# Semaphore credits for the cross-image waits, and one PSUM bank per strip in the second binary convolution

A Trainium2 kernel in raw Bass, reviewed for correctness before it was run.

## The reference

~~~python
import numpy as np
import jax
import jax.numpy as jnp
def _softmax(x, axis=-1):
    return jax.nn.softmax(x, axis=axis)
def _gelu(x):
    return jax.nn.gelu(x, approximate=True)
def _silu(x):
    return jax.nn.silu(x)
def _sigmoid(x):
    return jax.nn.sigmoid(x)
def _layernorm(x, axis=-1, eps=1e-5):
    m = jnp.mean(x, axis=axis, keepdims=True)
    v = jnp.var(x, axis=axis, keepdims=True)
    return (x - m) / jnp.sqrt(v + eps)
def _scatter_add(tgt, idx, src, axis=0):
    return tgt.at[idx].add(src)
def _segment_sum(src, seg, n):
    return jax.ops.segment_sum(src, seg, n)
kernel_name = 'mk_conv_seq_d2_conv_nchw128_335c05'
def setup_inputs(seed: int = 0):
    np.random.seed(seed)
    _w = jnp.asarray
    def _rec_inputs():
        import jax
        import jax.numpy as jnp
        _gk = jax.random.key(seed)
        x = -0.0002023 + 1 * jax.random.normal(jax.random.fold_in(_gk, 1), (16, 128, 56, 56), jnp.float32)
        return x
    x = _rec_inputs()
    def _L0_conv_setup():
        import jax, jax.numpy as jnp
        import numpy as np
        B, C, H, W = (16, 128, 56, 56)
        QK, HEADS, NWIN, TOPK, MLPR = (128, 4, 7, 4, 3)
        HD_Q, HD_V = (QK // HEADS, C // HEADS)
        WH, WW = (H // NWIN, W // NWIN)
        P2, W2 = (NWIN * NWIN, WH * WW)
        SCALE = QK ** (-0.5)
        def _dwconv(x, w, b):
            y = jax.lax.conv_general_dilated(x, w, (1, 1), 'SAME', feature_group_count=x.shape[1], dimension_numbers=('NCHW', 'OIHW', 'NCHW'))
            return y + b[None, :, None, None]
        def _ln(x, g, b):
            m = x.mean(-1, keepdims=True)
            v = ((x - m) ** 2).mean(-1, keepdims=True)
            return (x - m) * jax.lax.rsqrt(v + 1e-06) * g + b
        def _win(t):
            b, _, _, c = t.shape
            return t.reshape(b, NWIN, WH, NWIN, WW, c).transpose(0, 1, 3, 2, 4, 5).reshape(b, P2, WH, WW, c)
        def _unwin(t):
            b, c = (t.shape[0], t.shape[-1])
            return t.reshape(b, NWIN, NWIN, WH, WW, c).transpose(0, 1, 3, 2, 4, 5).reshape(b, H, W, c)
        key = jax.random.key(seed)
        ks = jax.random.split(key, 8)
        p = lambda k, sh: (0.02 * jax.random.normal(k, sh)).astype(jnp.float32)
        return {'x': jax.random.normal(ks[0], (B, C, H, W), dtype=jnp.float32), 'pos_w': p(ks[1], (C, 1, 3, 3)), 'pos_b': jnp.zeros((C,), jnp.float32), 'ln1_g': jnp.ones((C,), jnp.float32), 'ln1_b': jnp.zeros((C,), jnp.float32), 'qkv_w': p(ks[2], (C, 2 * QK + C)), 'qkv_b': jnp.zeros((2 * QK + C,), jnp.float32), 'lepe_w': p(ks[3], (C, 1, 5, 5)), 'lepe_b': jnp.zeros((C,), jnp.float32), 'wo_w': p(ks[4], (C, C)), 'wo_b': jnp.zeros((C,), jnp.float32), 'ln2_g': jnp.ones((C,), jnp.float32), 'ln2_b': jnp.zeros((C,), jnp.float32), 'mlp_w1': p(ks[5], (C, MLPR * C)), 'mlp_b1': jnp.zeros((MLPR * C,), jnp.float32), 'mlp_w2': p(ks[6], (MLPR * C, C)), 'mlp_b2': jnp.zeros((C,), jnp.float32)}
    _L0_conv_all = _L0_conv_setup()
    _L0_conv_in = {k: v for k, v in _L0_conv_all.items() if k in ('pos_w', 'pos_b', 'ln1_g', 'ln1_b', 'qkv_w', 'qkv_b', 'lepe_w', 'lepe_b', 'wo_w', 'wo_b', 'ln2_g', 'ln2_b', 'mlp_w1', 'mlp_b1', 'mlp_w2', 'mlp_b2', )}
    del _L0_conv_all
    def _L1_conv_setup():
        import jax, jax.numpy as jnp
        import numpy as np
        from jax import lax
        EPS = 1e-05
        def _conv3x3(x, w):
            return lax.conv_general_dilated(x, w, window_strides=(1, 1), padding=((1, 1), (1, 1)), dimension_numbers=('NCHW', 'OIHW', 'NCHW'))
        def _batchnorm(y, gamma, beta):
            mean = jnp.mean(y, axis=(0, 2, 3), keepdims=True)
            var = jnp.var(y, axis=(0, 2, 3), keepdims=True)
            inv = lax.rsqrt(var + EPS)
            return (y - mean) * inv * gamma[None, :, None, None] + beta[None, :, None, None]
        key = jax.random.key(seed)
        k1, k2, k3 = jax.random.split(key, 3)
        N, C, H, W = (32, 128, 56, 56)
        x = jax.random.normal(k1, (N, C, H, W), dtype=jnp.float32)
        w1 = jax.random.normal(k2, (C, C, 3, 3), dtype=jnp.float32) * 0.05
        w2 = jax.random.normal(k3, (C, C, 3, 3), dtype=jnp.float32) * 0.05
        gamma1 = jnp.ones((C,), jnp.float32)
        beta1 = jnp.zeros((C,), jnp.float32)
        gamma2 = jnp.ones((C,), jnp.float32)
        beta2 = jnp.zeros((C,), jnp.float32)
        return {'x': x, 'w1': w1, 'gamma1': gamma1, 'beta1': beta1, 'w2': w2, 'gamma2': gamma2, 'beta2': beta2}
    _L1_conv_all = _L1_conv_setup()
    _L1_conv_in = {k: v for k, v in _L1_conv_all.items() if k in ('w1', 'gamma1', 'beta1', 'w2', 'gamma2', 'beta2', )}
    del _L1_conv_all
    return {
        "x": x,
        "L0_conv_pos_w": _L0_conv_in["pos_w"],
        "L0_conv_pos_b": _L0_conv_in["pos_b"],
        "L0_conv_ln1_g": _L0_conv_in["ln1_g"],
        "L0_conv_ln1_b": _L0_conv_in["ln1_b"],
        "L0_conv_qkv_w": _L0_conv_in["qkv_w"],
        "L0_conv_qkv_b": _L0_conv_in["qkv_b"],
        "L0_conv_lepe_w": _L0_conv_in["lepe_w"],
        "L0_conv_lepe_b": _L0_conv_in["lepe_b"],
        "L0_conv_wo_w": _L0_conv_in["wo_w"],
        "L0_conv_wo_b": _L0_conv_in["wo_b"],
        "L0_conv_ln2_g": _L0_conv_in["ln2_g"],
        "L0_conv_ln2_b": _L0_conv_in["ln2_b"],
        "L0_conv_mlp_w1": _L0_conv_in["mlp_w1"],
        "L0_conv_mlp_b1": _L0_conv_in["mlp_b1"],
        "L0_conv_mlp_w2": _L0_conv_in["mlp_w2"],
        "L0_conv_mlp_b2": _L0_conv_in["mlp_b2"],
        "L1_conv_w1": _L1_conv_in["w1"],
        "L1_conv_gamma1": _L1_conv_in["gamma1"],
        "L1_conv_beta1": _L1_conv_in["beta1"],
        "L1_conv_w2": _L1_conv_in["w2"],
        "L1_conv_gamma2": _L1_conv_in["gamma2"],
        "L1_conv_beta2": _L1_conv_in["beta2"],
    }
def reference(x, L0_conv_pos_w, L0_conv_pos_b, L0_conv_ln1_g, L0_conv_ln1_b, L0_conv_qkv_w, L0_conv_qkv_b, L0_conv_lepe_w, L0_conv_lepe_b, L0_conv_wo_w, L0_conv_wo_b, L0_conv_ln2_g, L0_conv_ln2_b, L0_conv_mlp_w1, L0_conv_mlp_b1, L0_conv_mlp_w2, L0_conv_mlp_b2, L1_conv_w1, L1_conv_gamma1, L1_conv_beta1, L1_conv_w2, L1_conv_gamma2, L1_conv_beta2):
    import jax
    import jax.numpy as jnp
    def _L0_conv_ref(x, pos_w, pos_b, ln1_g, ln1_b, qkv_w, qkv_b, lepe_w, lepe_b, wo_w, wo_b, ln2_g, ln2_b, mlp_w1, mlp_b1, mlp_w2, mlp_b2):
        import jax, jax.numpy as jnp
        import numpy as np
        B, C, H, W = (16, 128, 56, 56)
        QK, HEADS, NWIN, TOPK, MLPR = (128, 4, 7, 4, 3)
        HD_Q, HD_V = (QK // HEADS, C // HEADS)
        WH, WW = (H // NWIN, W // NWIN)
        P2, W2 = (NWIN * NWIN, WH * WW)
        SCALE = QK ** (-0.5)
        def _dwconv(x, w, b):
            y = jax.lax.conv_general_dilated(x, w, (1, 1), 'SAME', feature_group_count=x.shape[1], dimension_numbers=('NCHW', 'OIHW', 'NCHW'))
            return y + b[None, :, None, None]
        def _ln(x, g, b):
            m = x.mean(-1, keepdims=True)
            v = ((x - m) ** 2).mean(-1, keepdims=True)
            return (x - m) * jax.lax.rsqrt(v + 1e-06) * g + b
        def _win(t):
            b, _, _, c = t.shape
            return t.reshape(b, NWIN, WH, NWIN, WW, c).transpose(0, 1, 3, 2, 4, 5).reshape(b, P2, WH, WW, c)
        def _unwin(t):
            b, c = (t.shape[0], t.shape[-1])
            return t.reshape(b, NWIN, NWIN, WH, WW, c).transpose(0, 1, 3, 2, 4, 5).reshape(b, H, W, c)
        x = x + _dwconv(x, pos_w, pos_b)
        xh = x.transpose(0, 2, 3, 1)
        y = _ln(xh, ln1_g, ln1_b)
        qkv = y @ qkv_w + qkv_b
        q, kv = (qkv[..., :QK], qkv[..., QK:])
        qw, kvw = (_win(q), _win(kv))
        q_win = jax.lax.stop_gradient(qw.mean((2, 3)))
        k_win = jax.lax.stop_gradient(kvw[..., :QK].mean((2, 3)))
        logits = jnp.einsum('bpc,bqc->bpq', q_win * SCALE, k_win)
        _, idx = jax.lax.top_k(logits, TOPK)
        kv_pix = kvw.reshape(B, P2, W2, QK + C)
        kv_sel = jax.vmap(lambda t, i: t[i])(kv_pix, idx)
        k_sel = kv_sel[..., :QK].reshape(B, P2, TOPK * W2, HEADS, HD_Q)
        v_sel = kv_sel[..., QK:].reshape(B, P2, TOPK * W2, HEADS, HD_V)
        q_pix = qw.reshape(B, P2, W2, HEADS, HD_Q)
        att = jnp.einsum('bpqhd,bpkhd->bphqk', q_pix * SCALE, k_sel)
        att = jax.nn.softmax(att, axis=-1)
        o = jnp.einsum('bphqk,bpkhd->bpqhd', att, v_sel).reshape(B, P2, W2, C)
        o = _unwin(o)
        v_img = kv[..., QK:].transpose(0, 3, 1, 2)
        lepe = _dwconv(v_img, lepe_w, lepe_b).transpose(0, 2, 3, 1)
        o = (o + lepe) @ wo_w + wo_b
        xh = xh + o
        z = _ln(xh, ln2_g, ln2_b)
        z = jax.nn.gelu(z @ mlp_w1 + mlp_b1, approximate=False) @ mlp_w2 + mlp_b2
        xh = xh + z
        return xh.transpose(0, 3, 1, 2)
    def _L1_conv_ref(x, w1, gamma1, beta1, w2, gamma2, beta2):
        import jax, jax.numpy as jnp
        import numpy as np
        from jax import lax
        EPS = 1e-05
        def _conv3x3(x, w):
            return lax.conv_general_dilated(x, w, window_strides=(1, 1), padding=((1, 1), (1, 1)), dimension_numbers=('NCHW', 'OIHW', 'NCHW'))
        def _batchnorm(y, gamma, beta):
            mean = jnp.mean(y, axis=(0, 2, 3), keepdims=True)
            var = jnp.var(y, axis=(0, 2, 3), keepdims=True)
            inv = lax.rsqrt(var + EPS)
            return (y - mean) * inv * gamma[None, :, None, None] + beta[None, :, None, None]
        w1b = w1 + lax.stop_gradient(jnp.sign(w1) - w1)
        w2b = w2 + lax.stop_gradient(jnp.sign(w2) - w2)
        out = jax.nn.relu(_batchnorm(_conv3x3(x, w1b), gamma1, beta1))
        out = _batchnorm(_conv3x3(out, w2b), gamma2, beta2)
        out = out + x
        return jax.nn.relu(out)
    def _gn(v, G=32, eps=1e-5):
        B_, C_, H_, W_ = v.shape
        g = v.reshape(B_, G, C_ // G, H_, W_)
        m = jnp.mean(g, axis=(2, 3, 4), keepdims=True)
        s = jnp.var(g, axis=(2, 3, 4), keepdims=True)
        return ((g - m) / jnp.sqrt(s + eps)).reshape(v.shape)
    def _ln_c(v, eps=1e-6):
        m = jnp.mean(v, axis=1, keepdims=True)
        s = jnp.var(v, axis=1, keepdims=True)
        return (v - m) / jnp.sqrt(s + eps)
    def _ln_t(v, eps=1e-5):
        m = jnp.mean(v, axis=-1, keepdims=True)
        s = jnp.var(v, axis=-1, keepdims=True)
        return (v - m) / jnp.sqrt(s + eps)
    def _to_tokens(v):
        B_, C_, H_, W_ = v.shape
        return v.reshape(B_, C_, H_ * W_).transpose(0, 2, 1)
    def _from_tokens(t, like):
        B_, C_, H_, W_ = like.shape
        return t.transpose(0, 2, 1).reshape(B_, C_, H_, W_)
    x = _L0_conv_ref(x, L0_conv_pos_w, L0_conv_pos_b, L0_conv_ln1_g, L0_conv_ln1_b, L0_conv_qkv_w, L0_conv_qkv_b, L0_conv_lepe_w, L0_conv_lepe_b, L0_conv_wo_w, L0_conv_wo_b, L0_conv_ln2_g, L0_conv_ln2_b, L0_conv_mlp_w1, L0_conv_mlp_b1, L0_conv_mlp_w2, L0_conv_mlp_b2)
    x = _L1_conv_ref(x, L1_conv_w1, L1_conv_gamma1, L1_conv_beta1, L1_conv_w2, L1_conv_gamma2, L1_conv_beta2)
    return x
_drawn_inputs = setup_inputs
def setup_inputs(seed=0):
    import zlib
    import numpy as np
    out = dict(_drawn_inputs(seed))
    spreads = {'L0_conv_pos_b': (0.0, 0.1),
     'L0_conv_ln1_g': (1.0, 0.6),
     'L0_conv_ln1_b': (0.0, 0.8),
     'L0_conv_qkv_b': (0.0, 0.443),
     'L0_conv_lepe_b': (0.0, 0.455),
     'L0_conv_wo_b': (0.0, 0.1),
     'L0_conv_ln2_g': (1.0, 0.6),
     'L0_conv_ln2_b': (0.0, 2.0),
     'L0_conv_mlp_b1': (0.0, 0.526),
     'L0_conv_mlp_b2': (0.0, 0.1),
     'L1_conv_gamma1': (1.0, 0.2),
     'L1_conv_beta1': (0.0, 0.1),
     'L1_conv_gamma2': (1.0, 0.2),
     'L1_conv_beta2': (0.0, 0.1)}
    factors = {'L0_conv_qkv_w': 7.085, 'L0_conv_lepe_w': 8.0}
    for name, (base, spread) in spreads.items():
        noise = np.random.default_rng([zlib.crc32(name.encode()), seed]).standard_normal(out[name].shape)
        drawn = base * np.exp(spread * noise) if base else spread * noise
        out[name] = jnp.asarray(drawn.astype(out[name].dtype))
    for name, factor in factors.items():
        out[name] = (out[name] * factor).astype(out[name].dtype)
    return out
~~~

## The kernel before

This version passed the check below.

Parts that the change does not touch are left out, as marked.

~~~python
from contextlib import ExitStack
import numpy as np
import concourse.bass as bass
from concourse import mybir
F32 = mybir.dt.float32
F32R = mybir.dt.float32r
U32 = mybir.dt.uint32
ALU = mybir.AluOpType
ACT = mybir.ActivationFunctionType
AX = mybir.AxisListType
P = 128
H = W = 56
PIX = H * W
NWIN = 7
WIN = 8
WPIX = WIN * WIN
NW = NWIN * NWIN
STRIP = WIN * W
HEADS, HD = 4, 32
TOPK = 4
KEYS = TOPK * WPIX
PAIR = 2 * WPIX
HID = 3
SCALE = float(P) ** -0.5
LN_EPS = 1e-6
BN_EPS = 1e-5
LT = 112
NLT = PIX // LT
LPS = STRIP // LT
SHIFTS = [(0, 0), (0, 2), (0, 3), (1, 0)]
PLACES = [(0, 0), (0, 1), (1, 0), (1, 2), (2, 1), (3, 0), (3, 2), (4, 1)]
NS, NP = len(SHIFTS), len(PLACES)
VW = W + 4
VROWS = H + 6
RLEN = (WIN + 4) * VW
CW = W + 2
TAPS3 = [(dy, dx) for dy in (-1, 0, 1) for dx in (-1, 0, 1)]
VEC = {}
# ... lines 39 to 44 left out
NVEC = _n
# ... lines 46 to 58 left out
def build(nc, x, vec, wqkv, wo, w1, w2, cw1, cw2, eye, centre, eye4, out, nb, dump=None):
    x3_dram = nc.dram_tensor("x3_scratch", [nb, P, PIX], F32).ap()
    y1_dram = nc.dram_tensor("y1_scratch", [nb, P, PIX], F32).ap()
    y2_dram = nc.dram_tensor("y2_scratch", [nb, P, PIX], F32).ap()
    with ExitStack() as ctx:
        def sb(name, shape, dt=F32):
            return ctx.enter_context(nc.sbuf_tensor(name, shape, dt))
        def sem(name):
            return ctx.enter_context(nc.semaphore(name))
        ps = ctx.enter_context(nc.psum_tensor("ps", [P, 8, 512], F32))
# ... lines 69 to 84 left out
        pos_centre = bias[:, 7:8]
        def v_(name, i=0):
            return vec_sb[:, VEC[name] + i:VEC[name] + i + 1]
        arena = sb("arena", [P, 6 * PIX])
# ... lines 89 to 129 left out
        S = {n: sem(n) for n in (
# ... lines 131 to 145 left out
        SLOT_STRIPS = (4, 3)
# ... lines 147 to 150 left out
        def image_loop(e, body):
            if nb > 1:
                with e.Fori(0, nb - 1) as b:
                    body(b, False)
            body(nb - 1, True)
        def window_rows(e, step):
            with e.Fori(0, NWIN // 2) as t:
                for half in range(2):
                    for j in range(NWIN):
                        step(2 * t + half, half, j, False)
            for j in range(NWIN):
                step(NWIN - 1, 0, j, True)
        @block.sync
        def _(e):
# ... lines 165 to 171 left out
            def image(b, last):
# ... lines 173 to 176 left out
                e.dma_start(key_off[0:1, :], top_off[:, :]).then_inc(S["offsets_placed"], 16)
                e.wait_ge(S["v_kept"], b * NWIN + NWIN)
                for s in range(NWIN):
                    if s >= 2:
                        e.wait_ge(S["lepe_made"], b * NWIN + s - 1)
                    for k, (sy, sx) in enumerate(SHIFTS):
                        for g in range(HEADS):
                            at = WIN * s * VW + sy * VW + sx
                            e.dma_start(shifted[HD * k:HD * k + HD, s % 2, g, :],
                                        vpad[HD * g:HD * g + HD, at:at + RLEN]).then_inc(S[f"shifted{s % 2}"], 16)
                e.wait_ge(S["x3_done"], b * NWIN + NWIN)
                e.dma_start(x3_dram[bass.ds(b, 1)].rearrange("a p n -> (a p) n"), x2).then_inc(S["x3_stored"], 16)
                e.wait_ge(S["conv_kept"], b * NWIN + NWIN)
                e.dma_start(y1_dram[bass.ds(b, 1)].rearrange("a p n -> (a p) n"), xc).then_inc(S["y1_stored"], 16)
            image_loop(e, image)
            def part_b(b, i):
                yin, yout = arena[:, i * PIX:(i + 1) * PIX], arena[:, (2 + i) * PIX:(3 + i) * PIX]
                return yin, yout
            e.wait_ge(S["hidden_made"], 3 * NWIN * nb)
            e.dma_start(xhat[:, 0:9 * P], cw2).then_inc(S["signs2_loaded"], 16)
            e.wait_ge(S["y1_stored"], 16 * nb)
            e.wait_ge(S["x3_stored"], 16 * nb)
            for i in range(2):
                e.dma_start(arena[:, i * PIX:(i + 1) * PIX], y1_dram[i]).then_inc(S[f"b_loaded{i}"], 16)
            half = nb // 2
            def store_b(t, i):
                e.wait_ge(S["b_kept"], t * 2 * NWIN + (i + 1) * NWIN)
                e.dma_start(y2_dram[bass.ds(t * 2 + i, 1)].rearrange("a p n -> (a p) n"),
                            arena[:, (2 + i) * PIX:(3 + i) * PIX]).then_inc(S[f"b_stored{i}"], 16)
            def load_b(t, i):
                e.wait_ge(S["b_lo"], t * 2 * NWIN + (i + 1) * NWIN)
                e.dma_start(arena[:, i * PIX:(i + 1) * PIX],
                            y1_dram[bass.ds(t * 2 + i + 2, 1)].rearrange("a p n -> (a p) n")
                            ).then_inc(S[f"b_loaded{i}"], 16)
            if half > 1:
                with e.Fori(0, half - 1) as t:
                    for i in range(2):
                        load_b(t, i)
                        store_b(t, i)
            for i in range(2):
                store_b(half - 1, i)
            for i in range(2):
                e.wait_ge(S[f"b_stored{i}"], 16 * half)
            e.wait_ge(S["b_stats"], NWIN * nb)
            def load_c(t, i):
                e.dma_start(arena[:, 2 * i * PIX:(2 * i + 1) * PIX],
                            y2_dram[bass.ds(t * 2 + i, 1)].rearrange("a p n -> (a p) n")).then_inc(S[f"c_loaded{i}"], 16)
                e.dma_start(arena[:, (2 * i + 1) * PIX:(2 * i + 2) * PIX],
                            x3_dram[bass.ds(t * 2 + i, 1)].rearrange("a p n -> (a p) n")).then_inc(S[f"c_loaded{i}"], 16)
            def store_c(t, i):
                e.wait_ge(S["c_relu"], t * 2 + i + 1)
                e.dma_start(out[bass.ds(t * 2 + i, 1)].rearrange("a p n -> (a p) n"),
                            arena[:, 2 * i * PIX:(2 * i + 1) * PIX]).then_inc(S[f"c_stored{i}"], 16)
            for i in range(2):
                load_c(0, i)
            if half > 1:
                with e.Fori(0, half - 1) as t:
                    for i in range(2):
                        store_c(t, i)
                        e.wait_ge(S[f"c_stored{i}"], 16 * t + 16)
                        load_c(t + 1, i)
            for i in range(2):
                store_c(half - 1, i)
            for i in range(2):
                e.wait_ge(S[f"c_stored{i}"], 16 * half)
        @block.tensor
        def _(e):
            e.wait_ge(S["setup_loaded"], 144)
            for c in range(3):
                e.matmul(ps[:, 0, c:c + 1], wqkv_sb[:, c * P:(c + 1) * P], v_("ln1_b"), start=True, stop=True)
            for c in range(HID):
                mm = e.matmul(ps[:, 0, 3 + c:4 + c], w1_sb[:, c * P:(c + 1) * P], v_("ln2_b"), start=True, stop=True)
            mm.then_inc(S["setup_pe"], 1)
            def layer_norm(b, n, src):
                lb, off = 2 * NWIN, n * NWIN
                for s in range(NWIN):
                    if s >= 3:
                        e.wait_ge(S["squares"], b * lb + off + s - 2)
                    mm = e.matmul(ps[:, 5 + s % 3, 0:STRIP], centre_sb[:, :], src[:, s * STRIP:(s + 1) * STRIP],
                                  start=True, stop=True)
                    mm.then_inc(S["centred"], 1)
                    if s:
                        var_cols(b, n, s - 1)
# ... lines 260 to 263 left out
                for s in range(NWIN):
                    if s >= 2:
                        e.wait_ge(S["normed"], b * lb + off + s - 1)
                    for i in range(LPS):
                        k = LPS * s + i
                        mm = e.matmul(ps[:, 3 + s % 2, i * LT:(i + 1) * LT],
                                      eye_sb[0:NLT, k:k + 1].to_broadcast([NLT, P]), rstd_t[:, :],
                                      start=True, stop=True)
                    mm.then_inc(S["rstd_spread"], 1)
            def var_cols(b, n, s):
                e.wait_ge(S["squares"], b * 2 * NWIN + n * NWIN + s + 1)
                for i in range(LPS):
                    k = LPS * s + i
                    mm = e.matmul(ps[0:LT, 2, k:k + 1], sq[:, s % 2, i * LT:(i + 1) * LT], mean_col[:, :],
                                  start=True, stop=True)
                mm.then_inc(S["variances"], 1)
            def q_project(b, r):
                e.matmul(ps[:, 5, 0:STRIP], wqkv_sb[:, 0:P],
                         xhat[:, bass.ds(r * STRIP, STRIP)], start=True, stop=True).then_inc(S["q_made"], 1)
            regs = [e.alloc_register(f"pe_key{i}") for i in range(TOPK)]
            def scores(b, w, half, j, queries=None):
                e.load(regs, key_off[0:1, bass.ds(w * TOPK, TOPK)])
                at = [e.snap(r, min_val=0, max_val=(NW - 1) * WPIX) for r in regs]
                if queries is not None:
                    e.wait_ge(S["q_kept"], queries)
                for p in range(2):
                    for i in range(TOPK):
                        mm = e.matmul(ps[:, (half * NWIN + j) % 2, p * KEYS + i * WPIX:p * KEYS + (i + 1) * WPIX],
                                      q_sb[:, half, j, 2 * p:2 * p + 2, :].rearrange("p h q -> p (h q)"),
                                      k_sb[:, bass.ds(at[i], WPIX)], start=True, stop=True)
                mm.then_inc(S["scores_made"], 1)
            def image(b, last):
                e.wait_ge(S["pos_done"], b * 9 + 9)
                layer_norm(b, 0, x1)
                e.wait_ge(S["normed"], b * 2 * NWIN + NWIN)
                for s in range(NWIN):
                    xs = xhat[:, s * STRIP:(s + 1) * STRIP]
                    e.wait_ge(S["k_kept"], b * NWIN + s)
                    e.matmul(ps[:, 6, 0:STRIP], wqkv_sb[:, P:2 * P], xs, start=True, stop=True).then_inc(S["k_made"], 1)
                    e.wait_ge(S["v_kept"], b * NWIN + s)
                    e.matmul(ps[:, 7, 0:STRIP], wqkv_sb[:, 2 * P:3 * P], xs, start=True, stop=True).then_inc(S["v_made"], 1)
                    e.wait_ge(S["vt_kept"], b * 2 * NWIN + 2 * s)
                    for j in range(NWIN):
                        w = xhat[:, s * STRIP + j * WPIX:s * STRIP + (j + 1) * WPIX]
                        for o in (0, WPIX):
                            mm = e.matmul(ps[o:o + WPIX, j // 4, (j % 4) * P:(j % 4 + 1) * P], w,
                                          wqkv_sb[:, 2 * P:3 * P], start=True, stop=True)
                    mm.then_inc(S["vt_made"], 1)
                e.wait_ge(S["win_sums"], b + 1)
                e.matmul(ps[:, 2, 0:NW], wqkv_sb[:, 0:P], win_sum[:, :], start=True, stop=True)
                e.matmul(ps[:, 2, NW:2 * NW], wqkv_sb[:, P:2 * P], win_sum[:, :], start=True,
                         stop=True).then_inc(S["win_qk_made"], 1)
                e.wait_ge(S["win_qk_kept"], b * 2 + 2)
                e.matmul(ps[0:NW, 2, 128:128 + NW], qk_win[:, 0, :], qk_win[:, 1, :], start=True,
                         stop=True).then_inc(S["logits_made"], 1)
                q_project(b, 0)
                e.wait_ge(S["k_kept"], b * NWIN + NWIN)
                e.wait_ge(S["vt_kept"], b * 2 * NWIN + 2 * NWIN)
                e.wait_ge(S["logits_kept"], b + 1)
                hold(e, S["offsets_placed"], b * 16 + 16)
                scores(b, 0, 0, 0, b * 4 * NWIN + 4)
                scores(b, 1, 0, 1)
                def step(r, half, j, tail):
                    n = b * NW + r * NWIN + j
                    slot = (half * NWIN + j) % 2
                    e.wait_ge(S["probs_scaled"], n * 2 + 2)
                    for p in range(2):
                        for f in range(2):
                            mm = e.transpose(ps[:, 2, (2 * p + f) * P:(2 * p + f + 1) * P],
                                             probs[:, slot, p, f * P:(f + 1) * P], eye_sb[:, :])
                    mm.then_inc(S["probs_turned"], 1)
                    if j == 2 and not tail:
                        e.wait_ge(S["q_kept"], b * 4 * NWIN + r * 4 + 4)
                        q_project(b, r + 1)
                    if j < NWIN - 2:
                        scores(b, r * NWIN + j + 2, half, j + 2)
                    elif not tail:
                        scores(b, r * NWIN + j + 2, 1 - half, j + 2 - NWIN,
                               b * 4 * NWIN + r * 4 + 8 if j == NWIN - 2 else None)
                    e.wait_ge(S["turned_kept"], n + 1)
                    e.wait_ge(S["v_chosen"], n * 4 + 4)
                    if j == 0:
                        e.wait_ge(S["mixed_kept"], b * NWIN + r + 1)
                    for f in range(2):
                        for h in range(HEADS):
                            mm = e.matmul(ps[HD * h:HD * h + HD, 3 + half, j * WPIX:(j + 1) * WPIX],
# ... lines 350 to 352 left out
                                          start=(f == 0), stop=(f == 1))
                    mm.then_inc(S["mixed"], 1)
                window_rows(e, step)
                def lepe(s):
                    if s == 0:
                        e.wait_ge(S["v_kept"], b * NWIN + NWIN)
                    e.wait_ge(S[f"shifted{s % 2}"], (b * SLOT_STRIPS[s % 2] + s // 2 + 1) * ns)
                    if s >= 2:
                        e.wait_ge(S["lepe_kept"], b * NWIN + s - 1)
                    for t, (ty, tx) in enumerate(PLACES):
                        for g in range(HEADS):
                            src = shifted[:, s % 2, g, :].rearrange("p (h w) -> p h w", w=VW)
                            mm = e.matmul(ps[HD * g:HD * g + HD, 6 + s % 2, 0:STRIP],
                                          lepe_sb[:, g * NP + t, :], src[:, ty:ty + WIN, tx:tx + W],
                                          start=(t == 0), stop=(t == NP - 1))
                    mm.then_inc(S["lepe_made"], 1)
                lepe(0)
                e.wait_ge(S["mixed_kept"], b * NWIN + NWIN + 2)
                for s in range(NWIN):
# ... lines 372 to 375 left out
                    e.wait_ge(S["lepe_kept"], b * NWIN + s + 1)
                    e.matmul(ps[:, s % 2, 0:STRIP], wo_sb[:, :], win(xc, s), start=True, stop=False)
                    e.matmul(ps[:, s % 2, 0:STRIP], wo_sb[:, :], lp[:, s % 2, :], start=False,
                             stop=True).then_inc(S["projected"], 1)
                e.wait_ge(S["x2_done"], b * NWIN + NWIN)
                layer_norm(b, 1, x2)
                def hidden(s):
                    if s == 0:
                        e.wait_ge(S["normed"], b * 2 * NWIN + 2 * NWIN)
                    else:
                        e.wait_ge(S["hidden_kept"], b * 3 * NWIN + 3 * s)
                    for c in range(HID):
                        e.matmul(ps[:, 5 + c, 0:STRIP], w1_sb[:, c * P:(c + 1) * P],
                                 xhat[:, s * STRIP:(s + 1) * STRIP], start=True, stop=True).then_inc(S["hidden_made"], 1)
                hidden(0)
                for s in range(NWIN):
                    if s + 1 < NWIN:
                        hidden(s + 1)
                    e.wait_ge(S["hidden_kept"], b * 3 * NWIN + 3 * s + 3)
                    if s >= 2:
                        e.wait_ge(S["x3_done"], b * NWIN + s - 1)
                    for c in range(HID):
                        mm = e.matmul(ps[:, s % 2, 0:STRIP], w2_sb[:, c, :], hid[:, s % 2, c, :],
                                      start=(c == 0), stop=(c == HID - 1))
                    mm.then_inc(S["mlp_made"], 1)
                binary_conv(b, cw_sign, S["hi_done"], S["lo_done"], S["conv_kept"], S["conv_made"])
            def binary_conv(b, signs, hi_done, lo_done, kept, made):
                for s in range(NWIN):
                    have = min(s + 2, NWIN)
                    e.wait_ge(hi_done, b * NWIN + have)
                    e.wait_ge(lo_done, b * NWIN + have)
                    if s >= 2:
                        e.wait_ge(kept, b * NWIN + s - 1)
                    else:
                        e.wait_ge(kept, b * NWIN)
                    for t, (dy, dx) in enumerate(TAPS3):
                        for part in (hi, lo):
                            src = part[:, :].rearrange("p (h w) -> p h w", w=CW)
                            mm = e.matmul(ps[:, 3 + s % 2, 0:STRIP], signs[:, t, :],
                                          src[:, WIN * s + 1 + dy:WIN * s + 1 + dy + WIN, 1 + dx:1 + dx + W],
                                          start=(t == 0 and part is hi), stop=(t == 8 and part is lo))
                    mm.then_inc(made, 1)
            image_loop(e, image)
            e.sem_inc(S["b_made"], NWIN)
            e.wait_ge(S["setup_dve"], 12)
            with e.Fori(0, nb) as b:
                binary_conv(b, cw_sign, S["b_hi"], S["b_lo"], S["b_kept"], S["b_made"])
        @block.scalar
        def _(e):
            def layer_norm(b, n):
                lb, off = 2 * NWIN, n * NWIN
                if n == 0:
                    e.wait_ge(S["y1_stored"], b * 16)
                    e.wait_ge(S["conv_stats"], b * NWIN)
                for s in range(NWIN):
                    e.wait_ge(S["centred"], b * lb + off + s + 1)
                    e.activation(xc[:, s * STRIP:(s + 1) * STRIP], ps[:, 5 + s % 3, 0:STRIP], ACT.Copy
                                 ).then_inc(S["centred_copied"], 1)
                    if s >= 2:
                        e.wait_ge(S["variances"], b * lb + off + s - 1)
                    e.activation(sq[:, s % 2, :], ps[:, 5 + s % 3, 0:STRIP], ACT.Square).then_inc(S["squares"], 1)
                e.wait_ge(S["eps_added"], b * 2 + n + 1)
                e.activation(ln_small[:, 1, :], ln_small[:, 0, :], ACT.Sqrt).then_inc(S["roots"], 1)
            def q_keep(b, half):
                for h in range(HEADS):
                    e.activation(q_sb[HD * h:HD * h + HD, half, :, h, :],
                                 ps[HD * h:HD * h + HD, 5, 0:STRIP].rearrange("p (j q) -> p j q", q=WPIX),
                                 ACT.Identity, bias=bq[HD * h:HD * h + HD, :], scale=SCALE).then_inc(S["q_kept"], 1)
# ... lines 444 to 449 left out
            def image(b, last):
                layer_norm(b, 0)
                for s in range(NWIN):
                    e.wait_ge(S["k_made"], b * NWIN + s + 1)
                    e.activation(k_sb[:, s * STRIP:(s + 1) * STRIP], ps[:, 6, 0:STRIP], ACT.Identity,
                                 bias=bk).then_inc(S["k_kept"], 1)
                    e.wait_ge(S["v_made"], b * NWIN + s + 1)
                    dst = vpad[:, :].rearrange("p (h w) -> p h w", w=VW)[:, 2 + WIN * s:2 + WIN * (s + 1), 2:2 + W]
                    e.activation(dst.rearrange("p r (x c) -> p r x c", c=WIN),
                                 ps[:, 7, 0:STRIP].rearrange("p (x r c) -> p r x c", r=WIN, c=WIN), ACT.Identity,
                                 bias=bv).then_inc(S["v_kept"], 1)
                e.wait_ge(S["q_made"], b * NWIN + 1)
                q_keep(b, 0)
                exp(b * NW, 0)
                exp(b * NW + 1, 1)
                def step(r, half, j, tail):
                    n = b * NW + r * NWIN + j
                    slot = (half * NWIN + j) % 2
                    e.wait_ge(S["probs_turned"], n + 1)
                    e.activation(probs_t[:, :], ps[:, 2, :], ACT.Copy).then_inc(S["turned_kept"], 1)
                    if j == 2 and not tail:
                        e.wait_ge(S["q_made"], b * NWIN + r + 2)
                        q_keep(b, 1 - half)
                    if j < NWIN - 2 or not tail:
                        exp(n + 2, slot)
# ... lines 475 to 482 left out
                for s in range(NWIN + 1):
# ... lines 484 to 490 left out
                    if s >= 1:
                        e.wait_ge(S["x3_done"], b * NWIN + s)
                        e.activation(inner(hi, s - 1), rows(x2, s - 1), ACT.Copy).then_inc(S["hi_done"], 1)
                for s in range(NWIN):
                    e.wait_ge(S["conv_made"], b * NWIN + s + 1)
                    e.activation(xc[:, s * STRIP:(s + 1) * STRIP], ps[:, 3 + s % 2, 0:STRIP],
                                 ACT.Copy).then_inc(S["conv_kept"], 1)
            image_loop(e, image)
            def bn_root(k):
                e.wait_ge(S["bn_dve"], k * 10 + 2)
                e.activation(bn_sb[:, 2:3], bn_sb[:, 1:2], ACT.Sqrt).then_inc(S["bn_act"], 1)
            bn_root(0)
            e.wait_ge(S["bn_dve"], 6)
            def part_b(t, i):
                b = t * 2 + i
                yin, yout = arena[:, i * PIX:(i + 1) * PIX], arena[:, (2 + i) * PIX:(3 + i) * PIX]
                e.wait_ge(S[f"b_loaded{i}"], 16 * t + 16)
                e.wait_ge(S[f"b_stored{i}"], 16 * t)
                e.wait_ge(S["b_stats"], t * 2 * NWIN)
                for s in range(NWIN + 2):
                    if s < NWIN:
                        e.wait_ge(S["b_made"], b * NWIN + min(s + 2, NWIN))
                        ys = yin[:, s * STRIP:(s + 1) * STRIP]
                        e.activation(ys, ys, ACT.Relu, bias=bn_sb[:, 5:6], scale=bn_sb[:, 4:5]).then_inc(S["relu_done"], 1)
                        e.wait_ge(S["relu_done"], b * NWIN + s + 1)
                        e.activation(inner(hi, s), rows(yin, s), ACT.Copy).then_inc(S["b_hi"], 1)
                    if s >= 2:
                        e.wait_ge(S["b_made"], b * NWIN + NWIN + s - 1)
                        e.activation(yout[:, (s - 2) * STRIP:(s - 1) * STRIP], ps[:, 3 + s % 2, 0:STRIP],
                                     ACT.Copy).then_inc(S["b_kept"], 1)
            with e.Fori(0, nb // 2) as t:
                part_b(t, 0)
                part_b(t, 1)
            bn_root(1)
            e.wait_ge(S["bn_dve"], 16)
            with e.Fori(0, nb // 2) as t:
                for i in range(2):
                    e.wait_ge(S["c_sum"], t * 2 + i + 1)
# ... lines 529 to 531 left out
        def _(e):
# ... lines 533 to 548 left out
            def image(b, last):
                e.wait_ge(S["offsets_placed"], b * 16 + 16)
                hold(e, S["vt_kept"], b * 2 * NWIN + 2 * NWIN)
                window_rows(e, lambda r, half, j, tail: choose(b, r, (half * NWIN + j) % 2, j))
            e.sem_inc(S["mixed"], 2)
            image_loop(e, image)
        @block.vector
        def _(e):
# ... lines 557 to 564 left out
            mark(e.tensor_tensor(bias[:, 3:6], ps[:, 0, 3:6], vec_sb[:, VEC["mlp_b1"]:VEC["mlp_b1"] + 3], ALU.add))
            mark(e.tensor_scalar(wqkv_sb[:, :], wqkv_sb[:, :], v_("ln1_g"), None, ALU.mult))
            mark(e.tensor_scalar(w1_sb[:, :], w1_sb[:, :], v_("ln2_g"), None, ALU.mult))
            mark(e.tensor_scalar(pos_centre, v_("pos_w", 4), 1.0, None, ALU.add))
            mark(e.tensor_tensor(lepe_sb[:, :, :], eye4_sb[:, :].unsqueeze(1).to_broadcast([P, HEADS * NP, HD]),
                                 vec_sb[:, VEC["lepe_taps"]:VEC["lepe_taps"] + HEADS * NP].unsqueeze(2)
                                 .to_broadcast([P, HEADS * NP, HD]), ALU.mult))
            def signs():
                negative, raw = k_sb[:, 0:9 * P], xhat[:, 0:9 * P]
                mark(e.tensor_scalar(negative, raw, 0.0, None, ALU.is_lt))
                e.wait_ge(S["setup_dve"], n_setup[0])
                mark(e.scalar_tensor_tensor(out=cw_sign[:, :, :].rearrange("p t c -> p (t c)"), in0=raw,
                                            scalar=0.0, in1=negative, op0=ALU.is_gt, op1=ALU.subtract))
            signs()
            e.wait_ge(S["setup_dve"], n_setup[0])
            mark(e.tensor_tensor(b_lepe, v_("lepe_b"), bv, ALU.add))
            mark(e.tensor_scalar(bq, bq, SCALE, None, ALU.mult))
            e.wait_ge(S["setup_dve"], n_setup[0])
            e.sem_inc(S["mixed_kept"], 2)
            order = [4, 0, 1, 2, 3, 5, 6, 7, 8]
            def pos_tap(base, k):
                t = order[k]
                dy, dx = TAPS3[t]
                if k == 0:
                    e.tensor_scalar(x1, xin, pos_centre, v_("pos_b"), ALU.mult, ALU.add).then_inc(S["pos_done"], 1)
                    return
                a, i = (z.rearrange("p (h w) -> p h w", w=W) for z in (x1, xin))
                y0, y1 = max(0, -dy), H - max(0, dy)
                c0, c1 = max(0, -dx), W - max(0, dx)
                e.wait_ge(S["pos_done"], base + k)
                acc = a[:, y0:y1, c0:c1]
                e.scalar_tensor_tensor(out=acc, in0=i[:, y0 + dy:y1 + dy, c0 + dx:c1 + dx], scalar=v_("pos_w", t),
                                       in1=acc, op0=ALU.mult, op1=ALU.add).then_inc(S["pos_done"], 1)
            def layer_norm(b, n, put):
# ... lines 599 to 611 left out
            def row_max(n, slot):
                e.wait_ge(S["scores_made"], n + 1)
                e.tensor_reduce(neg_max[:, slot, :], ps[:, slot, :].rearrange("p (a k) -> p a k", a=2), AX.X,
                                ALU.max, negate=True).then_inc(S["max_found"], 1)
            def scale_probs(n, slot):
                e.wait_ge(S["exp_done"], n * 2 + 2)
# ... lines 618 to 626 left out
            def image(b, last):
                layer_norm(b, 0, win)
                for s in range(NWIN):
                    e.wait_ge(S["vt_made"], b * NWIN + s + 1)
                    e.tensor_copy(vt[:, s * NWIN * P:(s * NWIN + 4) * P], ps[:, 0, :]).then_inc(S["vt_kept"], 1)
                    e.tensor_copy(vt[:, (s * NWIN + 4) * P:(s + 1) * NWIN * P], ps[:, 1, 0:3 * P]
                                  ).then_inc(S["vt_kept"], 1)
                    if s == 0:
                        e.wait_ge(S["normed"], b * 2 * NWIN + NWIN)
# ... lines 636 to 652 left out
                scale_probs(b * NW, 0)
                def step(r, half, j, tail):
                    n = b * NW + r * NWIN + j
                    slot = (half * NWIN + j) % 2
                    if j < NWIN - 2 or not tail:
                        row_max(n + 2, slot)
                    if j < NWIN - 1 or not tail:
                        scale_probs(n + 1, 1 - slot)
                    if j == NWIN - 1:
                        e.wait_ge(S["mixed"], n + 3)
                        e.tensor_copy(xc[:, bass.ds(r * STRIP, STRIP)], ps[:, 3 + half, 0:STRIP]
                                      ).then_inc(S["mixed_kept"], 1)
                window_rows(e, step)
                e.wait_ge(S["x3_stored"], b * 16)
                for s in range(NWIN):
                    e.wait_ge(S["projected"], b * NWIN + s + 1)
                    e.scalar_tensor_tensor(out=x2[:, s * STRIP:(s + 1) * STRIP], in0=ps[:, s % 2, 0:STRIP],
                                           scalar=v_("wo_b"), in1=x1[:, s * STRIP:(s + 1) * STRIP], op0=ALU.add,
                                           op1=ALU.add).then_inc(S["x2_done"], 1)
                layer_norm(b, 1, img)
                for s in range(NWIN):
                    e.wait_ge(S["mlp_made"], b * NWIN + s + 1)
                    xs = x2[:, s * STRIP:(s + 1) * STRIP]
                    e.scalar_tensor_tensor(out=xs, in0=ps[:, s % 2, 0:STRIP], scalar=v_("mlp_b2"), in1=xs,
                                           op0=ALU.add, op1=ALU.add).then_inc(S["x3_done"], 1)
                    if not last:
                        if s == 0:
                            e.wait_ge(S["x_loaded"], b * 16 + 32)
                        pos_tap(b * 9 + 9, s)
                    e.wait_ge(S["hi_done"], b * NWIN + s + 1)
                    e.tensor_tensor(inner(lo, s), rows(x2, s), inner(hi, s).bitcast(F32),
                                    ALU.subtract).then_inc(S["lo_done"], 1)
                for s in range(NWIN):
                    e.wait_ge(S["conv_kept"], b * NWIN + s + 1)
                    e.bn_stats(stats[:, bass.ds(b * NWIN + s, 1), :].rearrange("p a k -> p (a k)"),
                               xc[:, s * STRIP:(s + 1) * STRIP]).then_inc(S["conv_stats"], 1)
                    if not last and s in (0, 1):
                        pos_tap(b * 9 + 9, NWIN + s)
            image_loop(e, image)
            def batch_norm(k, counted, gamma, beta):
                def m(ins, n):
                    ins.then_inc(S["bn_dve"], n)
                e.wait_ge(counted, nb * NWIN)
                m(e.bn_aggr(bn_sb[:, 0:2], stats[:, :, :].rearrange("p a k -> p (a k)")), 1)
                e.wait_ge(S["bn_dve"], k * 10 + 1)
                m(e.tensor_scalar(bn_sb[:, 1:2], bn_sb[:, 1:2], BN_EPS, None, ALU.add), 1)
                e.wait_ge(S["bn_act"], k + 1)
                m(e.reciprocal(bn_sb[:, 3:4], bn_sb[:, 2:3]), 1)
                e.wait_ge(S["bn_dve"], k * 10 + 3)
                if k:
                    e.wait_ge(S["relu_done"], nb * NWIN)
                m(e.tensor_tensor(bn_sb[:, 4:5], bn_sb[:, 3:4], gamma, ALU.mult), 1)
                e.wait_ge(S["bn_dve"], k * 10 + 4)
                m(e.tensor_tensor(bn_sb[:, 2:3], bn_sb[:, 0:1], bn_sb[:, 4:5], ALU.mult), 1)
                e.wait_ge(S["bn_dve"], k * 10 + 5)
                m(e.tensor_tensor(bn_sb[:, 5:6], beta, bn_sb[:, 2:3], ALU.subtract), 5)
            batch_norm(0, S["conv_stats"], v_("gamma1"), v_("beta1"))
            e.wait_ge(S["signs2_loaded"], 16)
            signs()
            def part_b(t, i):
                b = t * 2 + i
                yin = arena[:, i * PIX:(i + 1) * PIX]
                for s in range(NWIN + 2):
                    if s < NWIN:
                        e.wait_ge(S["b_hi"], b * NWIN + s + 1)
                        e.tensor_tensor(inner(lo, s), rows(yin, s), inner(hi, s).bitcast(F32),
                                        ALU.subtract).then_inc(S["b_lo"], 1)
                    if s >= 2:
                        e.wait_ge(S["b_kept"], b * NWIN + s - 1)
                        e.bn_stats(stats[:, bass.ds(b * NWIN + s - 2, 1), :].rearrange("p a k -> p (a k)"),
                                   arena[:, (2 + i) * PIX + (s - 2) * STRIP:(2 + i) * PIX + (s - 1) * STRIP]).then_inc(S["b_stats"], 1)
            e.wait_ge(S["bn_dve"], 10)
            with e.Fori(0, nb // 2) as t:
                part_b(t, 0)
                part_b(t, 1)
            batch_norm(1, S["b_stats"], v_("gamma2"), v_("beta2"))
            e.wait_ge(S["bn_dve"], 20)
            with e.Fori(0, nb // 2) as t:
                for i in range(2):
                    e.wait_ge(S[f"c_loaded{i}"], 32 * t + 32)
                    u = arena[:, 2 * i * PIX:(2 * i + 1) * PIX]
                    e.scalar_tensor_tensor(out=u, in0=u, scalar=bn_sb[:, 4:5],
                                           in1=arena[:, (2 * i + 1) * PIX:(2 * i + 2) * PIX], op0=ALU.mult,
                                           op1=ALU.add).then_inc(S["c_sum"], 1)
def lay_out(inputs, nb):
# ... lines 738 to 746 left out
    put("mlp_b1", f[L0 + "mlp_b1"].reshape(HID, P).T, HID)
    for name in ("gamma1", "beta1", "gamma2", "beta2"):
        put(name, f["L1_conv_" + name].reshape(P, 1))
    lepe = f[L0 + "lepe_w"].reshape(P, 5, 5)
# ... lines 751 to 758 left out
    return {
        "x": np.ascontiguousarray(f["x"].reshape(-1, P, PIX)[:nb]),
        "vec": vec,
        "wqkv": f[L0 + "qkv_w"], "wo": f[L0 + "wo_w"], "w1": f[L0 + "mlp_w1"], "w2": f[L0 + "mlp_w2"],
        "cw1": conv(f["L1_conv_w1"]), "cw2": conv(f["L1_conv_w2"]),
        "eye": eye, "centre": eye - np.float32(1.0 / P), "eye4": np.tile(eye[0:HD, 0:HD], (4, 1)),
    }
def kernel(**inputs):
# ... lines 767 to 771 left out
    aps = {n: nc.dram_tensor(n, a.shape, F32, kind="ExternalInput").ap() for n, a in arrays.items()}
    out = nc.dram_tensor("out", (nb, P, PIX), F32, kind="ExternalOutput").ap()
# ... lines 774 to 777 left out
~~~

## The change

Waits that an early trip used to satisfy with a count of zero now rest on credits. Each credited semaphore is raised once at the start, and every wait on it moves up by the same amount, apart from the PE's wait on `b_kept`, which is rewritten for the new banks, so the first trip has the same form as the later ones. A few waits at the first strip of an image, in the first convolution at the first two strips, which earlier waits already imply, are dropped. The second convolution spreads its seven strips over PSUM banks 0 to 6 instead of alternating between 3 and 4, so a strip waits only for the evacuation of the same strip of the previous image.

~~~diff
--- before.py
+++ after.py
@@ -187,21 +187,23 @@
                 e.wait_ge(S["x3_done"], b * NWIN + NWIN)
                 e.dma_start(x3_dram[bass.ds(b, 1)].rearrange("a p n -> (a p) n"), x2).then_inc(S["x3_stored"], 16)
                 e.wait_ge(S["conv_kept"], b * NWIN + NWIN)
                 e.dma_start(y1_dram[bass.ds(b, 1)].rearrange("a p n -> (a p) n"), xc).then_inc(S["y1_stored"], 16)
+            for name in ("x3_stored", "y1_stored", "b_stored0", "b_stored1"):
+                e.sem_inc(S[name], 16)
             image_loop(e, image)
             def part_b(b, i):
                 yin, yout = arena[:, i * PIX:(i + 1) * PIX], arena[:, (2 + i) * PIX:(3 + i) * PIX]
                 return yin, yout
             e.wait_ge(S["hidden_made"], 3 * NWIN * nb)
             e.dma_start(xhat[:, 0:9 * P], cw2).then_inc(S["signs2_loaded"], 16)
-            e.wait_ge(S["y1_stored"], 16 * nb)
-            e.wait_ge(S["x3_stored"], 16 * nb)
+            e.wait_ge(S["y1_stored"], 16 * nb + 16)
+            e.wait_ge(S["x3_stored"], 16 * nb + 16)
             for i in range(2):
                 e.dma_start(arena[:, i * PIX:(i + 1) * PIX], y1_dram[i]).then_inc(S[f"b_loaded{i}"], 16)
             half = nb // 2
             def store_b(t, i):
-                e.wait_ge(S["b_kept"], t * 2 * NWIN + (i + 1) * NWIN)
+                e.wait_ge(S["b_kept"], t * 2 * NWIN + (i + 2) * NWIN)
                 e.dma_start(y2_dram[bass.ds(t * 2 + i, 1)].rearrange("a p n -> (a p) n"),
                             arena[:, (2 + i) * PIX:(3 + i) * PIX]).then_inc(S[f"b_stored{i}"], 16)
             def load_b(t, i):
                 e.wait_ge(S["b_lo"], t * 2 * NWIN + (i + 1) * NWIN)
@@ -215,10 +217,10 @@
                         store_b(t, i)
             for i in range(2):
                 store_b(half - 1, i)
             for i in range(2):
-                e.wait_ge(S[f"b_stored{i}"], 16 * half)
-            e.wait_ge(S["b_stats"], NWIN * nb)
+                e.wait_ge(S[f"b_stored{i}"], 16 * half + 16)
+            e.wait_ge(S["b_stats"], NWIN * nb + 2 * NWIN)
             def load_c(t, i):
                 e.dma_start(arena[:, 2 * i * PIX:(2 * i + 1) * PIX],
                             y2_dram[bass.ds(t * 2 + i, 1)].rearrange("a p n -> (a p) n")).then_inc(S[f"c_loaded{i}"], 16)
                 e.dma_start(arena[:, (2 * i + 1) * PIX:(2 * i + 2) * PIX],
@@ -297,13 +299,16 @@
                 layer_norm(b, 0, x1)
                 e.wait_ge(S["normed"], b * 2 * NWIN + NWIN)
                 for s in range(NWIN):
                     xs = xhat[:, s * STRIP:(s + 1) * STRIP]
-                    e.wait_ge(S["k_kept"], b * NWIN + s)
+                    if s:
+                        e.wait_ge(S["k_kept"], b * NWIN + s)
                     e.matmul(ps[:, 6, 0:STRIP], wqkv_sb[:, P:2 * P], xs, start=True, stop=True).then_inc(S["k_made"], 1)
-                    e.wait_ge(S["v_kept"], b * NWIN + s)
+                    if s:
+                        e.wait_ge(S["v_kept"], b * NWIN + s)
                     e.matmul(ps[:, 7, 0:STRIP], wqkv_sb[:, 2 * P:3 * P], xs, start=True, stop=True).then_inc(S["v_made"], 1)
-                    e.wait_ge(S["vt_kept"], b * 2 * NWIN + 2 * s)
+                    if s:
+                        e.wait_ge(S["vt_kept"], b * 2 * NWIN + 2 * s)
                     for j in range(NWIN):
                         w = xhat[:, s * STRIP + j * WPIX:s * STRIP + (j + 1) * WPIX]
                         for o in (0, WPIX):
                             mm = e.matmul(ps[o:o + WPIX, j // 4, (j % 4) * P:(j % 4 + 1) * P], w,
@@ -397,37 +402,39 @@
                     for c in range(HID):
                         mm = e.matmul(ps[:, s % 2, 0:STRIP], w2_sb[:, c, :], hid[:, s % 2, c, :],
                                       start=(c == 0), stop=(c == HID - 1))
                     mm.then_inc(S["mlp_made"], 1)
-                binary_conv(b, cw_sign, S["hi_done"], S["lo_done"], S["conv_kept"], S["conv_made"])
-            def binary_conv(b, signs, hi_done, lo_done, kept, made):
+                binary_conv(b, cw_sign, S["hi_done"], S["lo_done"], S["conv_kept"], S["conv_made"], False,
+                            lambda s: 3 + s % 2)
+            def binary_conv(b, signs, hi_done, lo_done, kept, made, credits, bank):
                 for s in range(NWIN):
                     have = min(s + 2, NWIN)
                     e.wait_ge(hi_done, b * NWIN + have)
                     e.wait_ge(lo_done, b * NWIN + have)
-                    if s >= 2:
+                    if credits:
+                        e.wait_ge(kept, b * NWIN + s + 1)
+                    elif s >= 2:
                         e.wait_ge(kept, b * NWIN + s - 1)
-                    else:
-                        e.wait_ge(kept, b * NWIN)
                     for t, (dy, dx) in enumerate(TAPS3):
                         for part in (hi, lo):
                             src = part[:, :].rearrange("p (h w) -> p h w", w=CW)
-                            mm = e.matmul(ps[:, 3 + s % 2, 0:STRIP], signs[:, t, :],
+                            mm = e.matmul(ps[:, bank(s), 0:STRIP], signs[:, t, :],
                                           src[:, WIN * s + 1 + dy:WIN * s + 1 + dy + WIN, 1 + dx:1 + dx + W],
                                           start=(t == 0 and part is hi), stop=(t == 8 and part is lo))
                     mm.then_inc(made, 1)
             image_loop(e, image)
             e.sem_inc(S["b_made"], NWIN)
             e.wait_ge(S["setup_dve"], 12)
             with e.Fori(0, nb) as b:
-                binary_conv(b, cw_sign, S["b_hi"], S["b_lo"], S["b_kept"], S["b_made"])
+                binary_conv(b, cw_sign, S["b_hi"], S["b_lo"], S["b_kept"], S["b_made"], True, lambda s: s)
         @block.scalar
         def _(e):
+            e.sem_inc(S["b_kept"], NWIN)
             def layer_norm(b, n):
                 lb, off = 2 * NWIN, n * NWIN
                 if n == 0:
-                    e.wait_ge(S["y1_stored"], b * 16)
-                    e.wait_ge(S["conv_stats"], b * NWIN)
+                    e.wait_ge(S["y1_stored"], b * 16 + 16)
+                    e.wait_ge(S["conv_stats"], b * NWIN + NWIN)
                 for s in range(NWIN):
                     e.wait_ge(S["centred"], b * lb + off + s + 1)
                     e.activation(xc[:, s * STRIP:(s + 1) * STRIP], ps[:, 5 + s % 3, 0:STRIP], ACT.Copy
                                  ).then_inc(S["centred_copied"], 1)
@@ -504,10 +511,10 @@
             def part_b(t, i):
                 b = t * 2 + i
                 yin, yout = arena[:, i * PIX:(i + 1) * PIX], arena[:, (2 + i) * PIX:(3 + i) * PIX]
                 e.wait_ge(S[f"b_loaded{i}"], 16 * t + 16)
-                e.wait_ge(S[f"b_stored{i}"], 16 * t)
-                e.wait_ge(S["b_stats"], t * 2 * NWIN)
+                e.wait_ge(S[f"b_stored{i}"], 16 * t + 16)
+                e.wait_ge(S["b_stats"], t * 2 * NWIN + 2 * NWIN)
                 for s in range(NWIN + 2):
                     if s < NWIN:
                         e.wait_ge(S["b_made"], b * NWIN + min(s + 2, NWIN))
                         ys = yin[:, s * STRIP:(s + 1) * STRIP]
@@ -515,9 +522,9 @@
                         e.wait_ge(S["relu_done"], b * NWIN + s + 1)
                         e.activation(inner(hi, s), rows(yin, s), ACT.Copy).then_inc(S["b_hi"], 1)
                     if s >= 2:
                         e.wait_ge(S["b_made"], b * NWIN + NWIN + s - 1)
-                        e.activation(yout[:, (s - 2) * STRIP:(s - 1) * STRIP], ps[:, 3 + s % 2, 0:STRIP],
+                        e.activation(yout[:, (s - 2) * STRIP:(s - 1) * STRIP], ps[:, s - 2, 0:STRIP],
                                      ACT.Copy).then_inc(S["b_kept"], 1)
             with e.Fori(0, nb // 2) as t:
                 part_b(t, 0)
                 part_b(t, 1)
@@ -580,8 +587,10 @@
             mark(e.tensor_tensor(b_lepe, v_("lepe_b"), bv, ALU.add))
             mark(e.tensor_scalar(bq, bq, SCALE, None, ALU.mult))
             e.wait_ge(S["setup_dve"], n_setup[0])
             e.sem_inc(S["mixed_kept"], 2)
+            e.sem_inc(S["conv_stats"], NWIN)
+            e.sem_inc(S["b_stats"], 2 * NWIN)
             order = [4, 0, 1, 2, 3, 5, 6, 7, 8]
             def pos_tap(base, k):
                 t = order[k]
                 dy, dx = TAPS3[t]
@@ -662,9 +671,9 @@
                         e.wait_ge(S["mixed"], n + 3)
                         e.tensor_copy(xc[:, bass.ds(r * STRIP, STRIP)], ps[:, 3 + half, 0:STRIP]
                                       ).then_inc(S["mixed_kept"], 1)
                 window_rows(e, step)
-                e.wait_ge(S["x3_stored"], b * 16)
+                e.wait_ge(S["x3_stored"], b * 16 + 16)
                 for s in range(NWIN):
                     e.wait_ge(S["projected"], b * NWIN + s + 1)
                     e.scalar_tensor_tensor(out=x2[:, s * STRIP:(s + 1) * STRIP], in0=ps[:, s % 2, 0:STRIP],
                                            scalar=v_("wo_b"), in1=x1[:, s * STRIP:(s + 1) * STRIP], op0=ALU.add,
@@ -688,12 +697,12 @@
                                xc[:, s * STRIP:(s + 1) * STRIP]).then_inc(S["conv_stats"], 1)
                     if not last and s in (0, 1):
                         pos_tap(b * 9 + 9, NWIN + s)
             image_loop(e, image)
-            def batch_norm(k, counted, gamma, beta):
+            def batch_norm(k, counted, credits, gamma, beta):
                 def m(ins, n):
                     ins.then_inc(S["bn_dve"], n)
-                e.wait_ge(counted, nb * NWIN)
+                e.wait_ge(counted, nb * NWIN + credits)
                 m(e.bn_aggr(bn_sb[:, 0:2], stats[:, :, :].rearrange("p a k -> p (a k)")), 1)
                 e.wait_ge(S["bn_dve"], k * 10 + 1)
                 m(e.tensor_scalar(bn_sb[:, 1:2], bn_sb[:, 1:2], BN_EPS, None, ALU.add), 1)
                 e.wait_ge(S["bn_act"], k + 1)
@@ -705,9 +714,9 @@
                 e.wait_ge(S["bn_dve"], k * 10 + 4)
                 m(e.tensor_tensor(bn_sb[:, 2:3], bn_sb[:, 0:1], bn_sb[:, 4:5], ALU.mult), 1)
                 e.wait_ge(S["bn_dve"], k * 10 + 5)
                 m(e.tensor_tensor(bn_sb[:, 5:6], beta, bn_sb[:, 2:3], ALU.subtract), 5)
-            batch_norm(0, S["conv_stats"], v_("gamma1"), v_("beta1"))
+            batch_norm(0, S["conv_stats"], NWIN, v_("gamma1"), v_("beta1"))
             e.wait_ge(S["signs2_loaded"], 16)
             signs()
             def part_b(t, i):
                 b = t * 2 + i
@@ -717,16 +726,16 @@
                         e.wait_ge(S["b_hi"], b * NWIN + s + 1)
                         e.tensor_tensor(inner(lo, s), rows(yin, s), inner(hi, s).bitcast(F32),
                                         ALU.subtract).then_inc(S["b_lo"], 1)
                     if s >= 2:
-                        e.wait_ge(S["b_kept"], b * NWIN + s - 1)
+                        e.wait_ge(S["b_kept"], b * NWIN + NWIN + s - 1)
                         e.bn_stats(stats[:, bass.ds(b * NWIN + s - 2, 1), :].rearrange("p a k -> p (a k)"),
                                    arena[:, (2 + i) * PIX + (s - 2) * STRIP:(2 + i) * PIX + (s - 1) * STRIP]).then_inc(S["b_stats"], 1)
             e.wait_ge(S["bn_dve"], 10)
             with e.Fori(0, nb // 2) as t:
                 part_b(t, 0)
                 part_b(t, 1)
-            batch_norm(1, S["b_stats"], v_("gamma2"), v_("beta2"))
+            batch_norm(1, S["b_stats"], 2 * NWIN, v_("gamma2"), v_("beta2"))
             e.wait_ge(S["bn_dve"], 20)
             with e.Fori(0, nb // 2) as t:
                 for i in range(2):
                     e.wait_ge(S[f"c_loaded{i}"], 32 * t + 32)
~~~

## The check

The check is the build for the chip, then a run in the instruction-level simulator with its race detector on. The run must end, and the outputs must be finite and agree with the reference within bounds. The ways it can end:

A. it passes
B. a data race: two accesses to the same memory (SBUF, PSUM or DRAM) that nothing orders, a PSUM bank conflict among them
C. a semaphore race: a wait that different increments can meet, or an increment or clear that is not ordered with a wait and can change what the wait sees
D. deadlock or hang: instructions wait on each other for ever, whether the build finds the cycle, the simulator stops, or the run times out
E. NaN or inf turns up in an output or on the way
F. wrong values: finite, but they differ from the reference by more than the check allows
G. a read of memory that was never written or still holds another tile's data, or an access out of bounds
H. the build refuses the kernel: no space, an operand or instruction that the hardware rules do not allow, or a check of the builder such as low-precision accumulation
I. the chip stops the program with an error

## The review, before the run

**Credits against waits, with NWIN = 7.**

- `b_kept`: Scalar adds 7.
  - The store wait becomes `t * 2 * NWIN + (i + 2) * NWIN`, which is the old count plus 7.
  - Vector's wait becomes `b * NWIN + NWIN + s - 1`, also plus 7.
  - TensorE waits for `b * NWIN + s + 1`. That is 7 credits, plus 7(b-1) from older images, plus s+1 strips of image b-1, so bank s has been read. For b = 0 the values 1 to 7 are met by the credit alone.
- `b_stats`: Vector adds 14. Scalar waits for 14t+14, Sync for 7nb+14, and `batch_norm(1, …, 2 * NWIN, …)` for 7nb+14. All match.
- `conv_stats`: Vector adds 7. Scalar waits for 7b+7 and `batch_norm(0, …)` for 7nb+7. Both match.
- `x3_stored`, `y1_stored`, `b_stored0`, `b_stored1`: Sync adds 16 before `image_loop`. Every visible wait gains 16: Vector before `x2`, Scalar before `xc`, Scalar in `part_b`, and Sync's final waits.

**Could another increment meet a credited wait?** The first `x3_stored` DMA follows `x3_done`, which Vector produces only after passing `b * 16 + 16`. The `y1_stored` DMA follows `conv_kept`, which Scalar produces after its own wait. A `b_stored` DMA follows `b_kept`, again behind Scalar's wait. One DMA per semaphore is in flight, so partial completions of two transfers cannot mix.

**PSUM in the second convolution.**

- The PE writes `ps[:, s, …]` and Scalar reads `ps[:, s - 2, …]` at step s, so both use bank s for strip s. `b_made` (`b * NWIN + NWIN + s - 1`) orders the read after the write.
- Banks 0, 1, 2, 5 and 6 are newly used here, and each has a closed last reader from part A:
  - Banks 0 and 1 end with `x3_done`, which precedes `hi_done` and `lo_done`, and the PE waits for all seven of both.
  - Bank 2 ends with the variance path, before `normed`.
  - Banks 5 and 6 end with `hidden_kept`, which the PE waits for in full.
- Banks 3 and 4 are last read through `conv_kept`. Vector waits for that before `conv_stats`, then batch norm, and so before `b_hi` and `b_lo`.
- Each strip is one 18-matmul group in its own bank, 448 columns wide, with `start` on the first matmul. No group clears another's bits.

**`hi` and `lo` reuse.** The PE may now run further ahead, but Scalar still waits for `b_made >= b * NWIN + min(s + 2, NWIN)`. That covers the strips s-1, s and s+1 that read row block s. Vector's `lo` write follows `b_hi`, so it inherits the order.

**Dropped waits.** In the previous image the PE already waits for the full `k_kept` and `vt_kept` before `scores`, and the full `v_kept` in `lepe(0)`. The old `kept >= b * NWIN` for conv strips 0 and 1 is implied: Scalar passes all of `conv_kept` before the next image's `squares`, which the PE waits for. The latest users of banks 3 and 4 are covered by `normed` in `hidden(0)`.

**Deadlock.** Strip s needs `hi` and `lo` up to s+1. Scalar asks for strip s-2 at step s, after writing `hi(s)`. Vector writes `lo(s)` before asking for strip s-2 to be kept. No cycle appears, and the b = 0 credits never depend on later work.

**Arena reuse.** Sync waits for both full store counts, now `16 * nb + 16`, before loading y1. Scalar sees that through `b_loaded`. `yout` is rewritten only after `b_stored` and `b_stats`.

**Numerics.** Operands, accumulation order and statistics are unchanged.

**Least trusted place.** It is the plain `e.sem_inc(S[name], 16)` on semaphores that DMAs also raise. The Trainium skill (DMA: Bandwidth & Descriptors) advises a dedicated semaphore that is zero at its first DMA use. Arithmetic and ordering hold, so only a builder or simulator rule could object. A wait on a credited semaphore in an omitted section would also matter, but the visible sets look complete.

Chances: A 0.80, B 0.04, C 0.06, D 0.03, E 0.01, F 0.02, G 0.01, H 0.02, I 0.01.

Forecast: A

## The result

The version passed the check.

## Which parts matter

Each of these was run through the same check:

- the change without its part at lines 191 to 203 (from `image_loop(e, image)`) of the kernel before: deadlocked ("DeadlockException: Deadlock detected! / simulate(): machine quiescent with 26 timeline(s) still parked — deadlock: /   core 0 I-10284: parked on SemWait { wait: SyncWait { sync_type: semaphore, id: 159, ant_name: Some("y1_stored"), wait_mode: sem_ge_reg, wait_value: None, wait_reg: Some("Activation_tmp_5422") }, receive_overhead_ns: 4 }")
- the change without its part at lines 428 to 519 (from `e.wait_ge(S["y1_stored"], b * 16)`) of the kernel before: failed with a data race ("RaceCondition: Single-core race (core 0) / WRITE(arena) without proper synchronization with prior op READ(arena) that updates y1_stored to 32, but this WRITE only waited on y1_stored >= 0. The prior op is SDMA packets on HWDGE queue of SP (qSPDynamicHW) engines 0,1,2,3,4,5,6,7,8,9,10,11,12,13,14,15 (#125 on engine 0). / Prior Instruction I-224 :  SP DMACopy wait:S[conv_kept]>=R[SP_tmp_87] out=[dt.float32@y1_scratch_set:R[SP_tmp_220][[3136, 128], [1, 3136]], R64[SP_bcreg1_lo:SP_bcreg1_hi]] in=[dt.float32@arena_set+9408:[[18816, 128], [1, 3136]], R64[SP_bc")

## Why

**The credits and their waits belong together.** The change adds a credit to a semaphore and raises the waits on it by the same amount, apart from the PE's wait on `b_kept`, which is rewritten for the new banks. The two runs with a part left out break that pairing from each side.

**Credit missing, wait raised.** The first run lacks the Sync lines `for name in ("x3_stored", "y1_stored", "b_stored0", "b_stored1"):` and `e.sem_inc(S[name], 16)`. It also puts back Sync's old waits on `y1_stored`, `x3_stored` and, in `store_b`, `b_kept`, which all come after the image loop.
- Scalar's `image` opens with `layer_norm(b, 0)`, which waits for `S["y1_stored"], b * 16 + 16`. Its `conv_kept` increments come at the end of the same image.
- Sync's `image` ends by waiting for `S["conv_kept"], b * NWIN + NWIN`, then issues the y1 store.
- At b = 0 Scalar needs 16 and has 0. Scalar therefore waits for Sync's store, and Sync waits for Scalar's `conv_kept`.

The tool reports a timeline parked on `y1_stored` with wait register `Activation_tmp_5422`. It does not print the trip. By the count above, the first trip cannot be passed.

**Wait not raised, credit present.** The second run puts back `S["y1_stored"], b * 16` among other Scalar lines.
- The y1 store of image 0 takes the semaphore from the credit's 16 to 32.
- In image 1 the old wait asks for 16, which the credit alone meets. Scalar can then overwrite `xc` while the store still reads it.

The tool names a WRITE of `arena`, whose instruction the printed text does not show, against the y1 store's READ that "updates y1_stored to 32". The read is at `arena_set+9408`, which is 3 * PIX. The message says the write waited for `>= 0`. The count gives 16 for image 1, and the printed text does not explain the difference.

**The other credits follow the same arithmetic.** `conv_stats` gains 7 on both of its waits, and `b_stats` gains 14 on all of its waits. `b_kept` gains 7 in `store_b` and in Vector's `part_b`. With the old `store_b` wait, each store's own wait would be met seven strips too soon, and a store could send out strips not yet written (not run alone).

**PSUM in the second convolution.** The PE writes bank `s` through `lambda s: s`, and Scalar reads `ps[:, s - 2, 0:STRIP]`.
- Read after write is held by `S["b_made"], b * NWIN + NWIN + s - 1`.
- Write after read is held by `e.wait_ge(kept, b * NWIN + s + 1)`. Take away the 7 credits and this asks for 7(b-1) + s + 1 evacuations, so strip `s` of image b-1 has left its bank.

If the old `3 + s % 2` stayed on Scalar's side alone, it would read the wrong banks. The second run reverted that line too, but it stopped earlier on the arena race, so this is not run in isolation.

**`hi` and `lo`.** More banks let the PE run further ahead. Scalar still holds each rewrite of `hi` behind `b_made >= b * NWIN + min(s + 2, NWIN)`, and `lo` follows `b_hi`.

**Dropped waits.** The `if s:` guards are safe because the PE waits for full `k_kept` and `vt_kept` counts before `scores`, and for full `v_kept` in `lepe(0)`. No run isolates them.

**What is settled.** The full change passes. For `y1_stored`, the credit and the raised wait are each needed. Nothing shown separates the bank change, the `b_stats` and `b_kept` credits or the dropped waits.

## On a chip

The Trainium skill (DMA: Bandwidth & Descriptors) says that a DMA's semaphore must be 0 at its first DMA use, and four of them now hold 16 by then. The simulator accepted this, and nothing shown tells whether a chip does. PSUM timing between Scalar and the PE on the new banks likewise rests on the semaphore counts in the code and was not run on a chip.

## The review in hindsight

The review forecast A, and the run agrees. The step that decided it was taking each credited semaphore in turn and comparing the credit with every wait: "Every visible wait gains 16: Vector before `x2`, Scalar before `xc`, Scalar in `part_b`, and Sync's final waits."

The two runs with a part left out show that this was the right place to look. Both failed on `y1_stored`, one with the credit missing and one with the wait not raised.

The review also asked whether another increment could meet a credited wait, and closed that by tracing each DMA back to Scalar's or Vector's own wait. That is the question a semaphore race would turn on.

It gave least trust to the plain `sem_inc` on semaphores that DMAs also raise. The check raised no objection to it, so the doubt stands only for a chip. The PSUM and dropped-wait arguments follow from the code, and no separate run tests them.

## What to carry to other kernels

When a change adds a starting credit to a semaphore, list every wait on it and check that each rose by exactly the credit; where a wait was also changed for another reason, as the PE's wait on `b_kept` was here, recount what it now guarantees. A raised wait without its credit can deadlock, here on the first trip, and a credit without its raised wait can let a later trip overwrite a buffer still being stored; the runs above show both for `y1_stored`. Do the sum on the first trip, on the second and on the waits after the loop, since each can catch what the others miss. If a DMA also raises the semaphore, remember that the Trainium skill asks for 0 at its first DMA use.
